# Two relational graph layers, then three mean-aggregating graph layers, with layer normalisation

A Trainium2 kernel in Tile, and a series of changes to it. Each change is traced through the code, then its result is given.

The kernel gathers source rows of 82500 edges by indirect DMA in 645 chunks of 128, scatters them through one-hot matmuls on TensorE, and applies relation weights held as fp16 high and low parts. Beside the first relational layer it counts edges into a dense matrix `AT`; beside the second it transposes `AT` block by block with `flip`. `finish_2` normalises each finished tile, projects it into `hl[0]` and stores its transpose in `hT`, while `early` and `early_self` already form parts of the first hidden layer and park them in `part_d` and `self_d`. The class `Steps` fixes the order in which this work is written; tile pools with a few slots per tag, and the dependencies traced between accesses, order the engines. After that, `Block` objects run the three hidden layers over column blocks of up to 512 nodes.

## The inputs

The reference program's inputs, by name, type and shape:

~~~text
x: float32 [2500, 256]
src: int32 [82500]
dst: int32 [82500]
edge_type_8: int32 [82500]
edge_weight1: float32 [82500, 1]
L0_gnn_basis: float32 [2, 8, 256, 256]
L0_gnn_coeff: float32 [2, 8, 8]
L0_gnn_bias: float32 [2, 256]
L1_gnn_W_in: float32 [256, 256]
L1_gnn_b_in: float32 [256]
L1_gnn_W_agg: float32 [3, 256, 256]
L1_gnn_W_self: float32 [3, 256, 256]
L1_gnn_b_hid: float32 [3, 256]
L1_gnn_W_out: float32 [256, 256]
L1_gnn_b_out: float32 [256]
~~~

## The kernel

This version passes the check below. Parts that the changes do not touch are left out, as marked.

~~~python
import math
from contextlib import ExitStack
import numpy as np
import concourse.bass as bass
import concourse.tile as tile
from concourse import mybir
from concourse._compat import with_exitstack
F32 = mybir.dt.float32
F16 = mybir.dt.float16
F8 = mybir.dt.float8e4
U8 = mybir.dt.uint8
I32 = mybir.dt.int32
AF = mybir.ActivationFunctionType
OP = mybir.AluOpType
AX = mybir.AxisListType
PSUM = bass.MemoryType.PSUM
DRAM = bass.MemoryType.DRAM
P = 128
N = 2500
E = 82500
D = 256
R = 8
B = 8
EPS = 1e-5
NCH = -(-E // P)
LAST = E - (NCH - 1) * P
NT = -(-N // P)
TRI = [(0, 7), (2, 12), (5, 16)]
QUI = [(0, 7), (2, 12), (5, 16), (9, 20), (12, 25)]
TW, QW = 16, 25
NTRI, NQUI = NCH // 3, NCH // 5
assert NTRI * 3 == NCH and NQUI * 5 == NCH
GT = 8
NG = -(-NTRI // GT)
NPAD = N + 28
DB = 512
NDB = -(-N // DB)
SC = 32.0
SW = 256.0
MARGIN = 4.8
GA = 15
SA = 8
GAP = 24
LAGA = 34
PARTS = [(0, 6), (6, 12), (12, 16)]
BATCH = [(320, 12), (442, 14), (584, 6)]
EARLY_SELF = [(j, o, 448 + 14 * (2 * j + o)) for j in range(3) for o in range(2)] + [(3, 0, 656), (3, 1, 659)]
def rows_of(t):
    return min(P, N - t * P)
def group_tiles():
    mean = E / N
    def dev(e):
        t = e / E
        return MARGIN * math.sqrt((E - N) * t * (1 - t)) + 40
    lo, hi = [], []
    for g in range(NG):
        e0, e1 = g * GT * 3 * P, min((g + 1) * GT * 3 * P, E) - 1
        lo.append(max(0, math.floor((e0 - dev(e0)) / mean) - 1) // P)
        hi.append((min(N, math.ceil((e1 + dev(e1)) / mean) + 2) - 1) // P)
    return lo, hi
TLO, THI = group_tiles()
NB = len(TRI) + len(QUI) + 1
NF = 2 * NT + 2 * NB + 3
def shape_constants():
    g = np.arange(NCH) // (GT * 3)
    crow = np.stack([np.array(TLO)[g] * P, np.array(THI)[g] * P])
    p = np.arange(P)
    ccol = np.concatenate([(p % TW)[:, None], (p[:, None] % 16 == np.arange(16)[None, :])], 1)
    cmax = np.array([b for _, b in TRI] + [b for _, b in QUI] + [P])
    cmin = np.array([a for a, _ in TRI] + [a for a, _ in QUI] + [0])
    return crow.astype(np.float32), ccol.astype(np.float32), np.concatenate([cmin, cmax]).astype(np.float32)
def bcast_rows(ap, n):
    return bass.AP(tensor=ap.tensor, offset=ap.offset, ap=[[0, P], [1, n]])
class Steps:
    def __init__(self):
        self.work = {}
        self.now = -1
    def at(self, step, fn, *args):
        assert step > self.now
        self.work.setdefault(step, []).append((fn, args))
    def run_until(self, step):
        while self.now < step:
            self.now += 1
            for fn, args in self.work.pop(self.now, ()):
                fn(*args)
def layernorm(nc, pool, y, n, eps):
    st = pool.tile([P, nc.vector.BN_STATS_DIM], F32, name="st")
    nc.vector.bn_stats(st[:n], y[:n])
    mv = pool.tile([P, nc.vector.BN_AGGR_DIM], F32, name="mv")
    nc.vector.bn_aggr(mv[:n], st[:n])
    sd = pool.tile([P, 1], F32, name="sd")
    nc.scalar.activation(sd[:n], mv[:n, 1:2], AF.Sqrt, bias=eps[:n])
    nc.vector.reciprocal(sd[:n], sd[:n])
    nc.vector.tensor_scalar(y[:n], y[:n], mv[:n, 0:1], sd[:n], op0=OP.subtract, op1=OP.mult)
def general(ctx, tc, x, srcT, dstT, etT, nrmT, basis, coeff, bias, w_in, b_in, w_agg, w_self, b_hid,
            w_out, b_out, out, x_d, h_d, x1_d):
    nc = tc.nc
    one = ctx.enter_context(tc.tile_pool(name="g_one", bufs=1))
    two = ctx.enter_context(tc.tile_pool(name="g_two", bufs=2))
    ps_s = ctx.enter_context(tc.tile_pool(name="g_ps_s", bufs=1, space=PSUM))
    ps_o = ctx.enter_context(tc.tile_pool(name="g_ps_o", bufs=1, space=PSUM))
    H = NT // 2
    iota = one.tile([P, H * P], F32, name="g_iota")
    nc.gpsimd.iota(iota, pattern=[[1, H * P]], base=0, channel_multiplier=0,
                   allow_small_or_imprecise_dtypes=True)
    iop = one.tile([P, 1], F32, name="g_iop")
    nc.gpsimd.iota(iop, pattern=[[0, 1]], base=0, channel_multiplier=1,
                   allow_small_or_imprecise_dtypes=True)
    ident = one.tile([P, P], F32, name="g_ident")
    nc.vector.tensor_scalar(ident, iota[:, :P], iop, None, op0=OP.is_equal)
    eps = one.tile([P, 1], F32, name="g_eps")
    nc.vector.memset(eps, EPS)
    zero = one.tile([P, 2 * D], F32, name="g_zero")
    nc.vector.memset(zero, 0.0)
    ones = one.tile([P, D], F32, name="g_ones")
    nc.vector.memset(ones, 1.0)
    src = one.tile([P, NCH], I32, name="g_src")
    nc.sync.dma_start(src, srcT)
    rel = one.tile([P, NCH], I32, name="g_rel")
    nc.sync.dma_start(rel, etT)
    dst_i = one.tile([P, NCH], I32, name="g_dsti")
    nc.sync.dma_start(dst_i, dstT)
    nrm = one.tile([P, NCH], F32, name="g_nrm")
    nc.sync.dma_start(nrm, nrmT)
    dst = one.tile([P, NCH], F32, name="g_dst")
    nc.vector.tensor_copy(dst, dst_i)
    srcf = one.tile([P, NCH], F32, name="g_srcf")
    nc.vector.tensor_copy(srcf, src)
    srcr = one.tile([P, NCH], I32, name="g_srcr")
    nc.vector.tensor_scalar(srcr, src, float(R), None, op0=OP.mult)
    nc.vector.tensor_add(rel, srcr, rel)
    W0 = one.tile([P, 2, 2, R, D], F32, name="g_W0")
    cb = one.tile([P, B, 2, R], F32, name="g_cb")
    for b in range(B):
        nc.sync.dma_start(cb[:, b], bcast_rows(coeff[16 * b], 2 * R).rearrange("p (l r) -> p l r", l=2))
    for l in range(2):
        for h in range(2):
            for b in range(B):
                bs = two.tile([P, D], F32, name="g_bs")
# ... lines 140 to 147 left out
    W1 = one.tile([P, len(mats), 2, D], F32, name="g_W1")
# ... lines 149 to 151 left out
    bb = one.tile([P, len(rows), D], F32, name="g_bb")
    for k, m in enumerate(rows):
        nc.sync.dma_start(bb[:, k], bcast_rows(m, D))
    deg = one.tile([P, NT], F32, name="g_deg")
    def transposed(y, n):
        pt = ps_o.tile([P, 2, P], F32, name="g_pt")
        for f in range(2):
            nc.tensor.transpose(pt[:, f, :n], y[:n, f * P:(f + 1) * P], ident[:n, :n])
        yT = two.tile([P, 2, P], F32, name="g_yT")
        nc.vector.tensor_copy(yT[:, :, :n], pt[:, :, :n])
        return yT
    def segment_sum(table, ix, seg, weights, finish):
        for half in range(2):
            acc = ps_s.tile([P, H // 2, 2 * D], F32, name="g_acc")
            for k in range(H // 2):
                nc.tensor.matmul(acc[:, k], zero[:, :P], zero, start=True, stop=False, skip_group_check=True)
            def chunk(c, n):
                m = two.tile([P, 3], F32, name="g_m")
# ... lines 170 to 175 left out
                if table is not None:
                    o = two.tile([P, 1], I32, name="g_o")
                    nc.vector.tensor_copy(o[:n], ix[:n, c])
                    v = two.tile([P, D], F32, name="g_v")
# ... lines 180 to 182 left out
                S = two.tile([P, H, P], F32, name="g_S")
# ... lines 184 to 193 left out
    def project(h):
        for t in range(NT):
            n = rows_of(t)
            y = two.tile([P, D], F32, name="g_y")
            nc.sync.dma_start(y[:n], h[t * P:t * P + n])
            yT = transposed(y, n)
            xr = two.tile([P, R, D], F32, name="g_xr")
            for r in range(0, R, 2):
                po = ps_o.tile([P, 2, D], F32, name="g_po")
# ... lines 203 to 207 left out
    def product(ins, n, b):
        po = ps_o.tile([P, D], F32, name="g_pm")
        for k, (yT, m) in enumerate(ins):
            for f in range(2):
                nc.tensor.matmul(po[:n], yT[:, f, :n], W1[:, m, f], start=(k + f == 0),
                                 stop=(k == len(ins) - 1 and f == 1))
        z = two.tile([P, D], F32, name="g_z")
        nc.vector.tensor_add(z[:n], po[:n], bb[:n, b])
        return z
    def end_rel(t, acc):
        n = rows_of(t)
        y = two.tile([P, D], F32, name="g_y")
# ... lines 220 to 224 left out
        xt = two.tile([P, D], F32, name="g_xt")
# ... lines 226 to 234 left out
    def end_degree(t, acc):
        nc.vector.tensor_scalar(deg[:, t:t + 1], acc[:, 0:1], 1.0, None, op0=OP.max)
    segment_sum(None, None, srcf, False, end_degree)
    nc.vector.reciprocal(deg, deg)
    def end_mean(t, acc):
        n = rows_of(t)
        y = two.tile([P, D], F32, name="g_y")
        nc.vector.tensor_scalar(y[:n], acc[:n], deg[:n, t:t + 1], None, op0=OP.mult)
        aT = transposed(y, n)
        xt = two.tile([P, D], F32, name="g_xt")
# ... lines 245 to 252 left out
        xt = two.tile([P, D], F32, name="g_xt")
# ... lines 254 to 260 left out
def gnn_kernel(ctx, tc, x, srcT, dstT, etT, nrmT, dst3, dst5, dst5q, dstk, crow, ccol, cbnd,
# ... lines 262 to 264 left out
    dram = ctx.enter_context(tc.tile_pool(name="dram", bufs=1, space=DRAM))
    wr_d = dram.tile([2, 2, R, D, D], F16, name="wr_d")
    h1_d = dram.tile([N, D], F32, name="h1_d")
    x1_d = dram.tile([N, D], F32, name="x1_d")
    h2_d = dram.tile([N, D], F32, name="h2_d")
    xr_d = dram.tile([N, R, D], F32, name="xr_d")
    part_d = dram.tile([NDB, 2, P, DB], F32, name="part_d")
    self_d = dram.tile([NDB, 2, P, DB], F32, name="self_d")
    ideg_d = dram.tile([1, N], F32, name="ideg_d")
    fl = ctx.enter_context(tc.tile_pool(name="fl", bufs=1, side="right"))
    ok = fl.tile([P, NF], F32, name="ok")
    bad = fl.tile([P, 1], I32, name="bad")
# ... lines 277 to 280 left out
    with tc.tile_pool(name="end", bufs=1) as end, tc.tile_pool(name="ps_end", bufs=1, space=PSUM) as ps_end:
        one = end.tile([P, P], F32, name="one")
        nc.vector.memset(one, 1.0)
        s = end.tile([P, 1], F32, name="s")
        nc.vector.reduce_sum(s, ok, axis=AX.X)
        ps = ps_end.tile([P, 1], F32, name="ps")
# ... lines 287 to 293 left out
def fast_path(ctx, tc, x, srcT, dstT, etT, nrmT, dst3, dst5, dst5q, dstk, crow, ccol, cbnd,
# ... lines 295 to 297 left out
    keep = ctx.enter_context(tc.tile_pool(name="keep", bufs=1, side="right"))
    AT = keep.tile([P, NT, NPAD], F8, name="AT")
# ... lines 300 to 302 left out
    const = ctx.enter_context(tc.tile_pool(name="const", bufs=1))
    l0 = ctx.enter_context(ExitStack())
    edge = l0.enter_context(tc.tile_pool(name="edge", bufs=1))
    idx = edge.tile([P, NCH], I32, name="idx")
    HEAD = 48
    nc.sync.dma_start(idx[:, :HEAD], srcT[:, :HEAD])
    ident = const.tile([P, P], F32, name="ident")
    iota = const.tile([P, P], F32, name="iota")
    nc.gpsimd.iota(iota, pattern=[[1, P]], base=0, channel_multiplier=0,
                   allow_small_or_imprecise_dtypes=True)
    iop = const.tile([P, 1], F32, name="iop")
    nc.gpsimd.iota(iop, pattern=[[0, 1]], base=0, channel_multiplier=1,
                   allow_small_or_imprecise_dtypes=True)
    ccs = const.tile([P, 17], F32, name="ccs")
    eps = const.tile([P, 1], F32, name="eps")
    ones = const.tile([P, P], F16, name="ones")
    id16 = const.tile([P, P], F16, name="id16")
    one_r = const.tile([1, P], F32, name="one_r")
    gpool = l0.enter_context(tc.tile_pool(name="gpool", bufs=GA + 2))
    spool = l0.enter_context(tc.tile_pool(name="spool", bufs=SA + 4))
    apool = l0.enter_context(tc.tile_pool(name="apool", bufs=2))
    rpool = l0.enter_context(tc.tile_pool(name="rpool", bufs=2))
    ps_a = l0.enter_context(tc.tile_pool(name="ps_a", bufs=2, space=PSUM))
    ps_t = l0.enter_context(tc.tile_pool(name="ps_t", bufs=1, space=PSUM))
    ps_acc = l0.enter_context(tc.tile_pool(name="ps_acc", bufs=3, space=PSUM))
    nrm = edge.tile([P, NCH], F32, name="nrm")
    key = edge.tile([P, NCH], F32, name="key")
    bk = edge.tile([P, NG], F32, name="bk")
    bias_r = edge.tile([1, 2, D], F32, name="bias_r")
    W = edge.tile([P, 2, 2, R, D], F16, name="W")
    l01 = ExitStack()
    build = l01.enter_context(tc.tile_pool(name="build", bufs=1))
    bwork = l01.enter_context(tc.tile_pool(name="bwork", bufs=8))
    ps_b = l01.enter_context(tc.tile_pool(name="ps_b", bufs=2, space=PSUM))
    iota16 = build.tile([P, NT * 13], F16, name="iota16")
    nc.gpsimd.iota(iota16, pattern=[[1, NT * 13]], base=0, channel_multiplier=0,
                   allow_small_or_imprecise_dtypes=True)
    sl = build.tile([P, NCH], F32, name="sl")
    keyA = build.tile([P, NCH], F32, name="keyA")
    bq = build.tile([1, NQUI], I32, name="bq")
    bmx = build.tile([P, NB], F32, name="bmx")
    bmn = build.tile([P, NB], F32, name="bmn")
    gathered = {}
    def gather(layer, c, table):
        n = P if c < NCH - 1 else LAST
        g = gpool.tile([P, D], F32, name="g")
        nc.gpsimd.indirect_dma_start(
            out=g[:n], out_offset=None, in_=table,
            in_offset=bass.IndirectOffsetOnAxis(ap=idx[:n, c:c + 1], axis=0))
        gathered[layer, c] = g
# ... lines 353 to 356 left out
    prep = prep_ctx.enter_context(tc.tile_pool(name="prep", bufs=1))
    ti = prep.tile([P, NCH], I32, name="ti")
    tj = prep.tile([P, NCH], I32, name="tj")
    tb = prep.tile([P, NCH], I32, name="tb")
    rel3 = prep.tile([P, NCH], F32, name="rel3")
    def keys(c0, c1):
        s = slice(c0, c1)
        nc.sync.dma_start(ti[:, s], dstT[:, s])
        nc.sync.dma_start(tb[:, s], bcast_rows(dst3[c0:c1], c1 - c0))
        nc.sync.dma_start(tj[:, s], etT[:, s])
        nc.sync.dma_start(nrm[:, s], nrmT[:, s])
        if c0:
            nc.sync.dma_start(idx[:, s], srcT[:, s])
    def keys_1(c0, c1):
        s = slice(c0, c1)
        nc.vector.tensor_sub(rel3[:, s], ti[:, s], tb[:, s])
        for j, (a, b) in enumerate(TRI):
            s = slice(c0 + j, c1, 3)
            nc.vector.tensor_scalar(key[:, s], tj[:, s], float(b - a), float(a), op0=OP.mult, op1=OP.subtract)
        s = slice(c0, c1)
        nc.vector.tensor_add(key[:, s], key[:, s], rel3[:, s])
# ... lines 378 to 386 left out
    cf = prep.tile([P, 2, R], F32, name="cf")
    nc.scalar.dma_start(cf.rearrange("p l r -> p (l r)"), coeff)
    mix = prep.tile([P, 2, R, 16], F32, name="mix")
    nc.vector.tensor_mul(mix, cf[:, :, :, None].to_broadcast([P, 2, R, 16]),
                         ccs[:, None, None, 1:17].to_broadcast([P, 2, R, 16]))
    def w_load(l, q):
        bs = prep.tile([P, 2, D], F32, name="bs", bufs=4)
        nc.sync.dma_start(bs, basis[l].rearrange("b (i k) o -> (b i) k o", k=16)[:, 2 * q:2 * q + 2])
        return bs
    def w_mix(l, q, bs, pool, name):
        wo = prep.tile([P, 2, 2, D], F16, name="wo", bufs=2)
        pw = pool.tile([P, 2, D], F32, name=name)
        nc.tensor.matmul(pw, mix[:, l].rearrange("p r i -> p (r i)"), bs, start=True, stop=True)
        nc.scalar.mul(wo[:, 0], pw, SW)
        nc.vector.scalar_tensor_tensor(wo[:, 1], pw, SW, wo[:, 0], op0=OP.mult, op1=OP.subtract)
        nc.scalar.dma_start(wr_d[l].rearrange("t r (i k) o -> (r i) t k o", k=16)[:, :, 2 * q:2 * q + 2], wo)
    def load_w(l):
        for t in range(2):
            for h in range(2):
                nc.sync.dma_start(W[:, t, h], wr_d[l, t, :, h * P:(h + 1) * P].rearrange("r p o -> p r o"))
    bss = [w_load(0, q) for q in range(4)]
    keys(HEAD, NCH)
    def w_first(q):
        w_mix(0, q, bss[q], ps_b, "pb")
        if q < 4:
            bss.append(w_load(0, q + 4))
        if q == 7:
            load_w(0)
    for q in range(8):
        steps.at(3 + 2 * q, w_first, q)
    tk = prep.tile([P, NG], I32, name="tk")
    def keys_2():
        keys_1(HEAD, NCH)
    def keys_3():
        nc.sync.dma_start(tk, dstk)
        nc.sync.dma_start(tb, bcast_rows(dst5, NCH))
        nc.sync.dma_start(bq, dst5q)
        nc.sync.dma_start(bias_r, bias[None])
    def keys_4():
        nc.vector.tensor_scalar(tj, idx, 127, None, op0=OP.bitwise_and)
        nc.vector.tensor_copy(sl, tj)
        nc.vector.tensor_scalar(tj, idx, 7, None, op0=OP.logical_shift_right)
        nc.vector.tensor_sub(rel3, ti, tb)
        for j, (a, b) in enumerate(QUI):
            s = slice(j, NCH, 5)
            nc.vector.tensor_scalar(keyA[:, s], tj[:, s], float(b - a), float(a), op0=OP.mult, op1=OP.subtract)
        nc.vector.tensor_add(keyA, keyA, rel3)
        nc.vector.tensor_copy(bk, tk)
        nc.vector.tensor_scalar(bk, bk, ccs[:, 0:1], None, op0=OP.add)
    def check_row(row):
        nc.sync.dma_start(tb if row is dst3 else tb.bitcast(F32), bcast_rows(row, NCH))
    def check(k, m, k_max=None, k_min=None):
        for j in range(m):
            v = rel3[:, j:NCH:m]
            if k_max is not False:
                nc.vector.tensor_reduce(bmx[:, k + j:k + j + 1], v, axis=AX.X, op=OP.max)
            if k_min is not False:
                nc.vector.tensor_reduce(bmn[:, k + j:k + j + 1], v, axis=AX.X, op=OP.min)
    def checks(k):
# ... lines 446 to 456 left out
        elif k == 3:
            nc.vector.tensor_sub(rel3, ti, tb.bitcast(F32))
            check(8, 1, k_min=False)
            bnd = prep.tile([P, 2 * NB], F32, name="bnd")
# ... lines 461 to 463 left out
    NZ = NT * NPAD // 4
    ZA = 16
    def zero(k):
        n = NZ // ZA
        nc.scalar.memzero(ATz[:, k * n:(k + 1) * n])
# ... lines 469 to 482 left out
    def count_hot(c):
        n = P if c < NCH - 1 else LAST
        a, b = QUI[c % 5]
        w = b - a
        ohs_[c] = ohs = bwork.tile([P, P], F16, name="ohs")
        nc.vector.tensor_scalar(ohs[:n], iota16[:n, :P], sl[:n, c:c + 1], None, op0=OP.is_equal)
        ohd_[c] = ohd = bwork.tile([P, NT * 13], F16, name="ohd")
        nc.vector.tensor_scalar(ohd[:n, :NT * w], iota16[:n, :NT * w], keyA[:n, c:c + 1], None, op0=OP.is_equal)
    def count_mm(c):
        n = P if c < NCH - 1 else LAST
        q, j = divmod(c, 5)
        a, b = QUI[j]
        if j == 0:
            pbs[q] = ps_b.tile([P, NT, QW], F32, name="pb")
        nc.tensor.matmul(pbs[q][:, :, a:b], ohs_.pop(c)[:n],
                         ohd_.pop(c)[:n, :NT * (b - a)].rearrange("p (s d) -> p s d", s=NT),
                         start=(j == 0), stop=(j == 4), skip_group_check=True)
    def count_add(q):
        v = nc.vector.value_load(bq[0:1, q:q + 1], min_val=0, max_val=N)
        s = ATu[:, :, bass.ds(v, QW)]
        nc.vector.tensor_add(s, s, pbs.pop(q))
    def count_at(c):
        late = c - (NCH - LAGA - 2)
        return c + LAGA if late < 0 else NCH + 12 + late // 2
# ... lines 507 to 517 left out
    def l0_layer(layer, s0, table, finalize):
        acc, agg, S_, psA_ = {}, {}, {}, {}
        def hot(c):
            n = P if c < NCH - 1 else LAST
            a, b = TRI[c % 3]
            S_[c] = S = spool.tile([P, R * 11], F32, name="S")
            nc.vector.tensor_scalar(S[:n, :R * (b - a)], iota[:n, :R * (b - a)], key[:n, c:c + 1],
                                    nrm[:n, c:c + 1], op0=OP.is_equal, op1=OP.mult)
        def scatter(c):
# ... lines 527 to 530 left out
            if k % GT == 0 and j == 0:
                agg[g] = apool.tile([P, 2, 2 * R, P], F16, name="agg")
            if bt == 0 and j == 0:
                psA_[bank] = ps_a.tile([P, 2 * R, 2 * TW], F32, name="psA")
            G, S = gathered.pop((layer, c)), S_.pop(c)
# ... lines 536 to 546 left out
        def transform(g, part, m, st):
            if part == 0:
                st["pt"] = ps_t.tile([P, D], F32, name="pt")
            for i in range(part * 4, part * 4 + 4):
                for q, t in ((0, 0), (0, 1), (1, 0)):
                    nc.tensor.matmul(st["pt"][:m], agg[g][:, q, i, :m], W[:, t, i // R, i % R],
                                     start=(i == 0 and q == t), stop=(i == 2 * R - 1 and q == 1))
            if part == 3:
                agg.pop(g)
        def select(g, m, st):
            for t in tiles_of[g]:
                st[t] = sel = rpool.tile([P, P], F32, name="sel", bufs=3)
                nc.vector.tensor_scalar(sel[:m], iota[:m], bk[:m, g:g + 1], -float(P * t),
                                        op0=OP.subtract, op1=OP.is_equal)
        def rows(g, m, st):
            st["rows"] = rpool.tile([P, D], F32, name="rows")
            nc.scalar.mul(st["rows"][:m], st["pt"][:m], 1.0 / (SC * SW))
        def begin(g):
            for t in tiles_of[g]:
                if g == first_group[t]:
                    acc[t] = ps_acc.tile([P, D], F32, name="acc")
                    nc.tensor.matmul(acc[t], one_r, bias_r[:, layer], start=True, stop=False)
        def spread(g, m, st):
            for t in tiles_of[g]:
                nc.tensor.matmul(acc[t], st[t][:m], st["rows"][:m], start=False, stop=(g == last_group[t]))
# ... lines 572 to 595 left out
    def finish_1(s, t, acc):
        n = rows_of(t)
        def a():
            h = rpool.tile([P, D], F32, name="rows")
            if t % 2:
                nc.scalar.activation(h[:n], acc.pop(t)[:n], AF.Relu)
            else:
                nc.vector.tensor_scalar(h[:n], acc.pop(t)[:n], 0.0, None, op0=OP.max)
            nc.sync.dma_start(h1_d[t * P:t * P + n], h[:n])
        steps.at(s, a)
        return s
# ... lines 607 to 612 left out
    hp = ctx.enter_context(tc.tile_pool(name="hp", bufs=1, side="right"))
    hl = [hp.tile([P, NT, 2, D], F16, name="hl0"), None]
    bh = hp.tile([P, 3, 2], F32, name="bh")
    hT = hp.tile([P, 2, 2, NT * P], F16, name="hT")
    Wm = hp.tile([P, 7, 2, 2, D], F16, name="Wm")
    l02 = ExitStack()
    env = {}
    def open_2():
        l01.close()
        env["one"] = l02.enter_context(tc.tile_pool(name="l02a", bufs=1))
        env["work"] = l02.enter_context(tc.tile_pool(name="work", bufs=2))
        env["ps_m"] = l02.enter_context(tc.tile_pool(name="ps_m", bufs=1, space=PSUM))
        env["ps_p"] = l02.enter_context(tc.tile_pool(name="ps_p", bufs=1, space=PSUM))
        env["Win"] = Win = env["one"].tile([P, 2, D], F32, name="Win")
        nc.sync.dma_start(Win, w_in.rearrange("(h p) o -> p h o", p=P))
        env["bin"] = bin_r = env["one"].tile([1, D], F32, name="bin_r")
        nc.sync.dma_start(bin_r, b_in[None])
        env["bo"] = bo_bc = env["one"].tile([P, D], F32, name="bo_bc")
        nc.sync.dma_start(bo_bc, bcast_rows(b_out, D))
    def layernorm(pool, y, n, okc, low):
        st = pool.tile([P, nc.vector.BN_STATS_DIM], F32, name="st")
        nc.vector.bn_stats(st[:n], y[:n])
        mv = pool.tile([P, nc.vector.BN_AGGR_DIM], F32, name="mv")
        nc.vector.bn_aggr(mv[:n], st[:n])
        sd = pool.tile([P, 1], F32, name="sd")
        nc.vector.tensor_scalar(ok[:n, okc:okc + 1], mv[:n, 1:2], 2.0 ** -10 if low else 1e30, None,
                                op0=OP.is_gt if low else OP.is_lt)
        def root():
            nc.scalar.activation(sd[:n], mv[:n, 1:2], AF.Sqrt, bias=eps[:n])
        def rest():
            nc.vector.reciprocal(sd[:n], sd[:n])
            nc.vector.tensor_scalar(y[:n], y[:n], mv[:n, 0:1], sd[:n], op0=OP.subtract, op1=OP.mult)
        return root, rest
    def finish_2(s, t, acc):
        n = rows_of(t)
        d0 = t * P
        st = {}
        def fetch():
            st["x"] = xt = env["work"].tile([P, D], F32, name="xt")
            nc.sync.dma_start(xt[:n], x[d0:d0 + n])
        def a():
            work = env["work"]
            st["y"] = y = work.tile([P, D], F32, name="y")
            nc.vector.tensor_add(y[:n], acc.pop(t)[:n], st["x"][:n])
            st["ln"] = layernorm(work, y, n, t, True)
        def a2():
            st["ln"][0]()
        def b():
            st["ln"][1]()
        def c():
            st["pT"] = pT = env["ps_m"].tile([P, 2, P], F32, name="pm")
            for f in range(2):
                nc.tensor.transpose(pT[:, f, :n], st["y"][:n, f * P:(f + 1) * P], ident[:n, :n])
        def d():
            st["xT"] = xT = env["work"].tile([P, 2, P], F32, name="xT")
            nc.scalar.copy(xT[:, :, :n], st["pT"][:, :, :n])
        def e():
            st["ph"] = ph = env["ps_m"].tile([P, D], F32, name="pm")
            nc.tensor.matmul(ph[:n], one_r[:, :n], env["bin"], start=True, stop=False)
            for f in range(2):
                nc.tensor.matmul(ph[:n], st["xT"][:, f, :n], env["Win"][:, f], start=False, stop=(f == 1))
        def f():
            nc.scalar.mul(hl[0][:n, t, 0], st["ph"][:n], SC)
        def g():
            nc.vector.scalar_tensor_tensor(hl[0][:n, t, 1], st["ph"][:n], SC, hl[0][:n, t, 0],
                                           op0=OP.mult, op1=OP.subtract)
        def turn():
            st["px"] = px = env["ps_m"].tile([P, 2, 2, P], F16, name="pm")
            for q in range(2):
                for f in range(2):
                    nc.tensor.transpose(px[:, q, f, :n], hl[0][:n, t, q, f * P:(f + 1) * P], id16[:n, :n])
        def turned():
            nc.scalar.copy(hT[:, :, :, d0:d0 + n], st["px"][:, :, :, :n])
        def end():
            nc.vector.tensor_add(st["y"][:n], st["y"][:n], env["bo"][:n])
            nc.sync.dma_start(x1_d[d0:d0 + n], st["y"][:n])
        for (t0, t1), (start, _) in zip(PARTS, BATCH):
            assert not t0 <= t < t1 or s + 12 < S1 + start, (t, s + 12 - S1)
        steps.at(s - 3, fetch)
        for k, fn in zip((0, 2, 3, 6, 7, 8, 10, 11, 12, 13, 14), (a, a2, b, c, d, e, f, g, end, turn, turned)):
            steps.at(s + k, fn)
        for j, _, start in EARLY_SELF:
            assert t // 4 != j or s + 14 < S1 + start, (t, s + 14 - S1)
        return s + 14
    def flip(i, j0):
        js = range(j0, min(j0 + 2, NT))
        ni, nj = rows_of(i), min(2 * P, N - j0 * P)
        px = env["ps_p"].tile([P, 2, 2, P], F32, name="pp")
        for k, j in enumerate(js):
            n = rows_of(j)
            nc.tensor.matmul(px[:n, 0, k, :ni], AT[:ni, i, j * P:j * P + n], id16[:ni, :ni], start=True, stop=True)
            if j != i:
                nc.tensor.matmul(px[:ni, 1, k, :n], AT[:n, j, i * P:i * P + ni], id16[:n, :n], start=True, stop=True)
        steps.at(steps.now + 1, flipped, i, j0, px)
    def flipped(i, j0, px):
        ni, nj = rows_of(i), min(2 * P, N - j0 * P)
        full = nj // P
        if full:
            nc.scalar.copy(AT[:, j0:j0 + full, i * P:i * P + ni], px[:, 0, :full, :ni], saturate=False)
        if nj % P:
            n = nj % P
            nc.scalar.copy(AT[:n, j0 + full, i * P:i * P + ni], px[:n, 0, full, :ni], saturate=False)
        o = P if i == j0 else 0
        if nj > o:
            nc.scalar.copy(AT[:ni, i, j0 * P + o:j0 * P + nj],
                           px[:ni, 1].rearrange("p k n -> p (k n)")[:, o:nj], saturate=False)
    def whole(i, k):
        n = NPAD // 2
        u = ATi[:, i, k * n // 4:(k + 1) * n // 4]
        if i == k == 0:
            env["bits"] = env["one"].tile([P, n // 4], I32, name="bits")
            env["deg"] = env["one"].tile([P, NT, 2], F32, name="deg")
            nc.vector.tensor_copy(env["bits"], u)
        else:
            nc.vector.tensor_tensor(env["bits"], env["bits"], u, op=OP.bitwise_or)
        nc.scalar.activation(AT[:, i, k * n:(k + 1) * n], ATu[:, i, k * n:(k + 1) * n], AF.Copy,
                             accum_out=env["deg"][:, i, k:k + 1], saturate=False)
    def degrees():
        bits, one = env["bits"], env["one"]
        nc.vector.tensor_scalar(bits, bits, 0xF0F0F0F0 - (1 << 32), None, op0=OP.bitwise_and)
        nc.vector.tensor_scalar(bits, bits, 0, None, op0=OP.is_equal)
        mn = one.tile([P, 1], F32, name="mn")
        nc.vector.tensor_reduce(mn, bits, axis=AX.X, op=OP.min)
        nc.vector.tensor_copy(ok[:, NF - 1:], mn)
        dg = one.tile([P, NT], F32, name="dg")
# ... lines 738 to 740 left out
        mx = one.tile([P, 1], F32, name="mx")
# ... lines 742 to 748 left out
    def early(b, u):
        j, h = divmod(u, 2)
        d0, w = j * DB, min(DB, N - j * DB)
        t0, t1 = PARTS[b]
        st = {}
        def mm(ts, first, last):
            if first:
                st["p"] = env["ps_p"].tile([P, DB], F32, name="pp")
                if b:
                    st["old"] = env["work"].tile([P, DB], F32, name="old")
                    nc.sync.dma_start(st["old"][:, :w], part_d[j, h, :, :w])
            for t in ts:
                for q in range(2):
                    nc.tensor.matmul(st["p"][:, :w], hl[0][:, t, q, h * P:(h + 1) * P], AT[:, t, d0:d0 + w],
                                     start=(t == t0 and q == 0), stop=(t == t1 - 1 and q == 1))
        def fin():
            new = st["old"] if b else env["work"].tile([P, DB], F32, name="old")
            if b:
                nc.vector.tensor_add(new[:, :w], st["p"][:, :w], new[:, :w])
            else:
                nc.vector.tensor_copy(new[:, :w], st["p"][:, :w])
            nc.sync.dma_start(part_d[j, h, :, :w], new[:, :w])
        s, gap = BATCH[b]
        s += S1 + u * gap
        half = (t0 + t1) // 2
        steps.at(s, mm, range(t0, half), True, False)
        steps.at(s + 1, mm, range(half, t1), False, True)
        steps.at(s + 3, fin)
    def weigh_part(pw, w, mat, mov, o, first, last):
        k = 0
        for f in range(2):
            for a, b in ((0, 0), (0, 1), (1, 0)):
                nc.tensor.matmul(pw[:, :w], mat[:, a, f, o * P:(o + 1) * P], mov[:, b, f],
                                 start=(first and k == 0), stop=(last and k == 5))
                k += 1
    def early_self(j, o):
        pw = env["ps_p"].tile([P, DB], F32, name="pp")
        weigh_part(pw, DB, Wm[:, 0], hT[:, :, :, j * DB:(j + 1) * DB], o, True, True)
        def out():
            sf = env["work"].tile([P, DB], F32, name="old")
            nc.vector.tensor_copy(sf, pw)
            nc.sync.dma_start(self_d[j, o], sf)
        steps.at(steps.now + 2, out)
    for j, o, start in EARLY_SELF:
        steps.at(S1 + start, early_self, j, o)
    steps.at(count_at(NCH - 1) + 6, open_2)
    def split_w(pool, name, m, dst, bufs=2):
        wt = pool.tile([P, 2 * D], F32, name=name, bufs=bufs).rearrange("p (h o) -> p h o", h=2)
        nc.sync.dma_start(wt, m.rearrange("(h p) o -> p h o", p=P))
        nc.scalar.mul(dst[:, 0], wt, SW)
        nc.vector.scalar_tensor_tensor(dst[:, 1], wt, SW, dst[:, 0], op0=OP.mult, op1=OP.subtract)
    def scale_bias():
        with nc.allow_non_contiguous_dma(reason="bias vectors by partition"):
            nc.sync.dma_start(bh, b_hid.rearrange("l (h p) -> p l h", p=P))
        nc.vector.tensor_scalar(bh, bh, SC, None, op0=OP.mult)
    steps.at(S1 + 42, scale_bias)
    for k, m in enumerate((w_self[0], w_agg[0], w_self[1], w_agg[1], w_self[2], w_agg[2], w_out)):
        steps.at(S1 + 110 + 28 * k, lambda k=k, m=m: split_w(env["work"], "old", m, Wm[:, k]))
    s = S1 + 16
    for i in range(NT):
        for k in range(2):
            steps.at(s, whole, i, k)
            s += 2
    steps.at(s, degrees)
    for i in range(NT):
        for j0 in range(i, NT, 2):
            steps.at(s, flip, i, j0)
            s += 2
    assert s <= S1 + BATCH[0][0]
    for b in range(len(PARTS)):
        for u in range(2 * NDB):
            early(b, u)
    load_w(1)
    for c in range(GA):
        gather(1, c, h1_d)
    hot, end2 = l0_layer(1, S1, h1_d, finish_2)
    for c in range(SA):
        hot(c)
    steps.run_until(max(end2, max(steps.work)))
    l02.close()
    l0.close()
    lp = ctx.enter_context(tc.tile_pool(name="lp", bufs=1))
    lw = ctx.enter_context(tc.tile_pool(name="lw", bufs=2))
    ps_g = ctx.enter_context(tc.tile_pool(name="ps_g", bufs=2, space=PSUM))
    ps_w = ctx.enter_context(tc.tile_pool(name="ps_w", bufs=2, space=PSUM))
    ps_x = ctx.enter_context(tc.tile_pool(name="ps_x", bufs=2, space=PSUM))
    hl[1] = lp.tile([P, NT, 2, D], F16, name="hl1")
    def weights(k):
        return Wm[:, k]
    class Block:
        def __init__(self, l, d0, w):
            self.l, self.d0, self.w = l, d0, w
            self.first = PARTS[-1][1] if l == 0 else 0
            self.tiles = range(d0 // P, -(-(d0 + w) // P))
        def fetch(self):
            w, d0 = self.w, self.d0
            self.idg = lw.tile([P, DB], F32, name="idg")
            nc.sync.dma_start(self.idg[:, :w], bcast_rows(ideg_d[0, d0:d0 + w], w))
            self.old = []
            if self.l == 0:
                for h in range(2):
                    old = lw.tile([P, DB], F32, name="tmp", bufs=5)
                    nc.sync.dma_start(old[:, :w], part_d[d0 // DB, h, :, :w])
                    self.old.append(old)
            self.selfs = []
            if self.l == 0 and w == DB:
                for o in range(2):
                    sf = lw.tile([P, DB], F32, name="sf", bufs=4)
                    nc.sync.dma_start(sf, self_d[d0 // DB, o])
                    self.selfs.append(sf)
            self.x1 = {}
        def fetch_x1(self):
            if self.l == 2:
                for t in self.tiles:
                    n = rows_of(t)
                    self.x1[t] = xr = lw.tile([P, DB], F32, name="tmp", bufs=5)[:, :D]
                    nc.sync.dma_start(xr[:n], x1_d[t * P:t * P + n])
        def aggregate(self, ss):
            if ss[0] == self.first:
                self.pg = ps_g.tile([P, 2, DB], F32, name="pg")
            for s in ss:
                k = rows_of(s)
                for h in range(2):
                    for q in range(2):
                        nc.tensor.matmul(self.pg[:, h, :self.w], hl[self.l % 2][:k, s, q, h * P:(h + 1) * P],
                                         AT[:k, s, self.d0:self.d0 + self.w],
                                         start=(s == self.first and q == 0), stop=(s == NT - 1 and q == 1))
        def mean(self):
            w = self.w
            self.agh = lw.tile([P, 2, 2, DB], F16, name="agh")
            ags = []
            for h in range(2):
                ags.append(lw.tile([P, DB], F32, name="ag"))
                ag = ags[h][:, :w]
                if self.old:
                    nc.vector.tensor_add(ag, self.pg[:, h, :w], self.old[h][:, :w])
                    nc.vector.tensor_mul(ag, ag, self.idg[:, :w])
                else:
                    nc.vector.tensor_mul(ag, self.pg[:, h, :w], self.idg[:, :w])
                nc.scalar.copy(self.agh[:, 0, h, :w], ag)
            for h in range(2):
                nc.vector.tensor_sub(self.agh[:, 1, h, :w], ags[h][:, :w], self.agh[:, 0, h, :w])
        def weigh(self, o):
            l, w, s = self.l, self.w, slice(self.d0, self.d0 + self.w)
            pw = ps_w.tile([P, DB], F32, name="pw")
            early = bool(self.selfs)
            if not early:
                weigh_part(pw, w, weights(2 * l), hT[:, :, :, s], o, True, False)
            weigh_part(pw, w, weights(2 * l + 1), self.agh[:, :, :, :w], o, early, True)
            h32 = lw.tile([P, DB], F32, name="h32")
            if early:
                nc.vector.tensor_add(h32, pw, self.selfs[o])
            nc.scalar.activation(h32[:, :w], (h32 if early else pw)[:, :w], AF.Relu, bias=bh[:, l, o:o + 1],
                                 scale=1.0 / SW)
            self.h32 = getattr(self, "h32", []) + [h32]
        def store_h(self):
            w, s = self.w, slice(self.d0, self.d0 + self.w)
            for o in range(2):
                nc.scalar.copy(hT[:, 0, o, s], self.h32[o][:, :w])
                nc.vector.tensor_sub(hT[:, 1, o, s], self.h32[o][:, :w], hT[:, 0, o, s])
        def turn(self, t):
            n = rows_of(t)
            if self.l < 2:
                px = ps_x.tile([P, 2, 2, P], F16, name="px")
                for q in range(2):
                    for f in range(2):
                        nc.tensor.transpose(px[:n, q, f], hT[:, q, f, t * P:t * P + n], id16)
                (nc.scalar.copy if t % 2 or self.l == 0 else nc.vector.tensor_copy)(
                    hl[(self.l + 1) % 2][:n, t], px[:n].rearrange("p q f n -> p q (f n)"))
                return
            px = ps_x.tile([P, D], F32, name="px")
            k = 0
            for f in range(2):
                for a, b in ((0, 0), (1, 0), (0, 1)):
                    nc.tensor.matmul(px[:n], hT[:, a, f, t * P:t * P + n], weights(6)[:, b, f],
                                     start=(k == 0), stop=(k == 5))
                    k += 1
            xr = self.x1[t]
            nc.vector.scalar_tensor_tensor(xr[:n], px[:n], 1.0 / (SC * SW), xr[:n], op0=OP.mult, op1=OP.add)
            for fn in layernorm(lw, xr, n, NT + t, False):
                fn()
            nc.sync.dma_start(out[t * P:t * P + n], xr[:n])
    blocks = [Block(l, d0, min(DB, N - d0)) for l in range(3) for d0 in range(0, N, DB)]
    blocks[-1:] = [Block(2, 2048, 256), Block(2, 2304, 128), Block(2, 2432, N - 2432)]
    blocks[0].fetch()
    def weigh_0(bl):
        bl.fetch_x1()
        bl.weigh(0)
    def weigh_1(bl):
        bl.weigh(1)
        bl.store_h()
    def follow(bl):
        return [lambda: weigh_0(bl), lambda: weigh_1(bl)] + [lambda t=t: bl.turn(t) for t in bl.tiles]
    first = blocks[:NDB]
    for j, bl in enumerate(first):
        blocks[j + 1].fetch()
        bl.aggregate(range(bl.first, NT))
        if j >= 3:
            for t in first[j - 3].tiles:
                first[j - 3].turn(t)
        bl.mean()
        if j >= 1:
# ... lines 951 to 954 left out
    for i in range(NDB, len(blocks)):
# ... lines 956 to 958 left out
        counts = after.get(len(side), [0] + [1] * 9)
        for k in range(NT // 2):
            bl.aggregate(range(2 * k, 2 * k + 2))
            for _ in range(counts[k]):
                if side:
                    side.pop(0)()
        assert not side
        bl.mean()
        side = follow(bl)
    for fn in side:
        fn()
_INS = ['L0_gnn_basis', 'L0_gnn_coeff', 'L0_gnn_bias', 'L1_gnn_W_in', 'L1_gnn_b_in', 'L1_gnn_W_agg',
        'L1_gnn_W_self', 'L1_gnn_b_hid', 'L1_gnn_W_out', 'L1_gnn_b_out']
def kernel(**inputs):
# ... lines 973 to 978 left out
    def give(name, a):
        a = np.ascontiguousarray(a)
        arrays[f"in_{name}_dram"] = a
        args.append(nc.dram_tensor(f"in_{name}_dram", a.shape, _mybir.dt.from_np(a.dtype), kind="ExternalInput").ap())
    def columns(name, fill):
        a = np.asarray(inputs[name]).reshape(E)
        if fill:
            a = np.concatenate([a, np.repeat(a[-1:], NCH * P - E)])
        else:
            a = np.pad(a, (0, NCH * P - E))
        return a.reshape(NCH, P)
# ... lines 990 to 1008 left out
    o = nc.dram_tensor("out_0_dram", (N, D), F32, kind="ExternalOutput").ap()
# ... lines 1010 to 1014 left out
~~~

## The check

Each version is built for the chip and then run in the instruction-level simulator with its race detector on. The run must end, and the outputs must be finite and agree with the reference within bounds. A version can fail by a data race (a PSUM bank conflict among them), a semaphore race, a deadlock, NaN or inf, wrong values, a read of memory that it has not written, or a refusal by the build. The simulator fills memory that was never written with NaN and refuses most reads of bytes that still belong to an earlier tile. Tile gives a tile its slot at its first write; tiles of one tag take their slots in the order in which the code first writes them, while other ready work may be reordered; a deadlock over slots is found when the kernel is built.

## Change 1, to the kernel above

~~~diff
--- before.py
+++ after.py
@@ -42,8 +42,8 @@
 SA = 8
 GAP = 24
 LAGA = 34
-PARTS = [(0, 6), (6, 12), (12, 16)]
-BATCH = [(320, 12), (442, 14), (584, 6)]
+PARTS = [(0, 6), (6, 12), (12, 16), (16, 18)]
+BATCH = [(320, 12), (442, 14), (584, 5), (635, 2)]
 EARLY_SELF = [(j, o, 448 + 14 * (2 * j + o)) for j in range(3) for o in range(2)] + [(3, 0, 656), (3, 1, 659)]
 def rows_of(t):
     return min(P, N - t * P)
@@ -751,18 +751,18 @@
         d0, w = j * DB, min(DB, N - j * DB)
         t0, t1 = PARTS[b]
         st = {}
+        def load():
+            st["old"] = env["work"].tile([P, DB], F32, name="old", bufs=5)
+            nc.sync.dma_start(st["old"][:, :w], part_d[j, h, :, :w])
         def mm(ts, first, last):
             if first:
                 st["p"] = env["ps_p"].tile([P, DB], F32, name="pp")
-                if b:
-                    st["old"] = env["work"].tile([P, DB], F32, name="old")
-                    nc.sync.dma_start(st["old"][:, :w], part_d[j, h, :, :w])
             for t in ts:
                 for q in range(2):
                     nc.tensor.matmul(st["p"][:, :w], hl[0][:, t, q, h * P:(h + 1) * P], AT[:, t, d0:d0 + w],
                                      start=(t == t0 and q == 0), stop=(t == t1 - 1 and q == 1))
         def fin():
-            new = st["old"] if b else env["work"].tile([P, DB], F32, name="old")
+            new = st["old"] if b else env["work"].tile([P, DB], F32, name="old", bufs=5)
             if b:
                 nc.vector.tensor_add(new[:, :w], st["p"][:, :w], new[:, :w])
             else:
@@ -771,9 +771,15 @@
         s, gap = BATCH[b]
         s += S1 + u * gap
         half = (t0 + t1) // 2
-        steps.at(s, mm, range(t0, half), True, False)
-        steps.at(s + 1, mm, range(half, t1), False, True)
-        steps.at(s + 3, fin)
+        if b:
+            steps.at(s - 2 if gap > 3 else s - 6, load)
+        if gap > 3:
+            steps.at(s, mm, range(t0, half), True, False)
+            steps.at(s + 1, mm, range(half, t1), False, True)
+            steps.at(s + 3, fin)
+        else:
+            steps.at(s, mm, range(t0, t1), True, True)
+            steps.at(s + 1, fin)
     def weigh_part(pw, w, mat, mov, o, first, last):
         k = 0
         for f in range(2):
@@ -785,7 +791,7 @@
         pw = env["ps_p"].tile([P, DB], F32, name="pp")
         weigh_part(pw, DB, Wm[:, 0], hT[:, :, :, j * DB:(j + 1) * DB], o, True, True)
         def out():
-            sf = env["work"].tile([P, DB], F32, name="old")
+            sf = env["work"].tile([P, DB], F32, name="old", bufs=5)
             nc.vector.tensor_copy(sf, pw)
             nc.sync.dma_start(self_d[j, o], sf)
         steps.at(steps.now + 2, out)
@@ -803,7 +809,7 @@
         nc.vector.tensor_scalar(bh, bh, SC, None, op0=OP.mult)
     steps.at(S1 + 42, scale_bias)
     for k, m in enumerate((w_self[0], w_agg[0], w_self[1], w_agg[1], w_self[2], w_agg[2], w_out)):
-        steps.at(S1 + 110 + 28 * k, lambda k=k, m=m: split_w(env["work"], "old", m, Wm[:, k]))
+        steps.at(S1 + 110 + 28 * k, lambda k=k, m=m: split_w(env["work"], "old", m, Wm[:, k], 5))
     s = S1 + 16
     for i in range(NT):
         for k in range(2):
~~~

This change adds a fourth early part for tiles 16 and 17, moves the read-back of `part_d` into its own `load` step ahead of the matmuls, and gives the "old" tag five buffers. Two things are to be checked: whether `hl[0]` tiles 16 and 17 are written before the units from `S1 + 635` read them, and whether five "old" slots serve every `load` issued ahead of `fin`.

`finish_2` runs `f` at `s + 10` and `g` at `s + 11`, which write both halves of an `hl[0]` tile. `zip(PARTS, BATCH)` now pairs `(16, 18)` with 635, so the assertion demands `s + 12 < S1 + 635` for tiles 16 and 17. By `group_tiles`, `TLO` passes tile 15 after group 22, whose last chunk is 551, and passes tile 17 after group 24, whose last chunk is 599. The kernel above meets 584 for tile 15, a margin of 33; 635 leaves 36. Both tiles are written before unit 0.

Unit u of the new part loads at 629 + 2u and adds at 636 + 2u. Its source in `part_d` was stored at 587 + 5u, which is earlier for all ten units. The load of unit 3 at 635 makes four live "old" tiles; `fin` of unit 0 at 636 precedes the load of unit 4 at 637. Unit 9 of the third part holds its tile from 627 to 632 beside two loads. `early_self` copies at 658 and 661, after the last `fin` at 654. The peak is four of five slots.

Verdict: it passes the check.

Result: the version passed the check.

## Change 2, on top of change 1

This one passes the check and is taken as given; a later change starts from it.

~~~diff
--- before.py
+++ after.py
@@ -43,8 +43,10 @@
 GAP = 24
 LAGA = 34
 PARTS = [(0, 6), (6, 12), (12, 16), (16, 18)]
-BATCH = [(320, 12), (442, 14), (584, 5), (635, 2)]
-EARLY_SELF = [(j, o, 448 + 14 * (2 * j + o)) for j in range(3) for o in range(2)] + [(3, 0, 656), (3, 1, 659)]
+BATCH = [[320 + 12 * u for u in range(10)], [442 + 14 * u for u in range(10)], [580 + 5 * u for u in range(10)],
+         [636, 638, 640, 642, 653, 656, 657, 658, 663, 668]]
+CLOSE = 634
+EARLY_SELF = [(j, o, 448 + 14 * (2 * j + o)) for j in range(3) for o in range(2)] + [(3, 0, 629), (3, 1, 632)]
 def rows_of(t):
     return min(P, N - t * P)
 def group_tiles():
@@ -686,7 +688,7 @@
         def end():
             nc.vector.tensor_add(st["y"][:n], st["y"][:n], env["bo"][:n])
             nc.sync.dma_start(x1_d[d0:d0 + n], st["y"][:n])
-        for (t0, t1), (start, _) in zip(PARTS, BATCH):
+        for (t0, t1), (start, *_) in zip(PARTS, BATCH):
             assert not t0 <= t < t1 or s + 12 < S1 + start, (t, s + 12 - S1)
         steps.at(s - 3, fetch)
         for k, fn in zip((0, 2, 3, 6, 7, 8, 10, 11, 12, 13, 14), (a, a2, b, c, d, e, f, g, end, turn, turned)):
@@ -756,7 +758,10 @@
             nc.sync.dma_start(st["old"][:, :w], part_d[j, h, :, :w])
         def mm(ts, first, last):
             if first:
-                st["p"] = env["ps_p"].tile([P, DB], F32, name="pp")
+                if steps.now > S1 + NCH + 4:
+                    st["p"] = ps_a.tile([P, 2 * R, 2 * TW], F32, name="psA").rearrange("p a b -> p (a b)")
+                else:
+                    st["p"] = env["ps_p"].tile([P, DB], F32, name="pp")
             for t in ts:
                 for q in range(2):
                     nc.tensor.matmul(st["p"][:, :w], hl[0][:, t, q, h * P:(h + 1) * P], AT[:, t, d0:d0 + w],
@@ -768,12 +773,12 @@
             else:
                 nc.vector.tensor_copy(new[:, :w], st["p"][:, :w])
             nc.sync.dma_start(part_d[j, h, :, :w], new[:, :w])
-        s, gap = BATCH[b]
-        s += S1 + u * gap
+        s = S1 + BATCH[b][u]
+        close = BATCH[b][u] >= CLOSE
         half = (t0 + t1) // 2
         if b:
-            steps.at(s - 2 if gap > 3 else s - 6, load)
-        if gap > 3:
+            steps.at(s - 5 if close else s - 2, load)
+        if not close:
             steps.at(s, mm, range(t0, half), True, False)
             steps.at(s + 1, mm, range(half, t1), False, True)
             steps.at(s + 3, fin)
@@ -791,7 +796,7 @@
         pw = env["ps_p"].tile([P, DB], F32, name="pp")
         weigh_part(pw, DB, Wm[:, 0], hT[:, :, :, j * DB:(j + 1) * DB], o, True, True)
         def out():
-            sf = env["work"].tile([P, DB], F32, name="old", bufs=5)
+            sf = env["work"].tile([P, DB], F32, name="sf", bufs=2)
             nc.vector.tensor_copy(sf, pw)
             nc.sync.dma_start(self_d[j, o], sf)
         steps.at(steps.now + 2, out)
~~~

## Change 3, on top of change 2

~~~diff
--- before.py
+++ after.py
@@ -861,12 +861,6 @@
                     old = lw.tile([P, DB], F32, name="tmp", bufs=5)
                     nc.sync.dma_start(old[:, :w], part_d[d0 // DB, h, :, :w])
                     self.old.append(old)
-            self.selfs = []
-            if self.l == 0 and w == DB:
-                for o in range(2):
-                    sf = lw.tile([P, DB], F32, name="sf", bufs=4)
-                    nc.sync.dma_start(sf, self_d[d0 // DB, o])
-                    self.selfs.append(sf)
             self.x1 = {}
         def fetch_x1(self):
             if self.l == 2:
@@ -902,15 +896,15 @@
         def weigh(self, o):
             l, w, s = self.l, self.w, slice(self.d0, self.d0 + self.w)
             pw = ps_w.tile([P, DB], F32, name="pw")
-            early = bool(self.selfs)
-            if not early:
-                weigh_part(pw, w, weights(2 * l), hT[:, :, :, s], o, True, False)
-            weigh_part(pw, w, weights(2 * l + 1), self.agh[:, :, :, :w], o, early, True)
+            k = 0
+            for mat, mov in ((2 * l, hT[:, :, :, s]), (2 * l + 1, self.agh[:, :, :, :w])):
+                for f in range(2):
+                    for a, b in ((0, 0), (0, 1), (1, 0)):
+                        nc.tensor.matmul(pw[:, :w], weights(mat)[:, a, f, o * P:(o + 1) * P], mov[:, b, f],
+                                         start=(k == 0), stop=(k == 11))
+                        k += 1
             h32 = lw.tile([P, DB], F32, name="h32")
-            if early:
-                nc.vector.tensor_add(h32, pw, self.selfs[o])
-            nc.scalar.activation(h32[:, :w], (h32 if early else pw)[:, :w], AF.Relu, bias=bh[:, l, o:o + 1],
-                                 scale=1.0 / SW)
+            nc.scalar.activation(h32[:, :w], pw[:, :w], AF.Relu, bias=bh[:, l, o:o + 1], scale=1.0 / SW)
             self.h32 = getattr(self, "h32", []) + [h32]
         def store_h(self):
             w, s = self.w, slice(self.d0, self.d0 + self.w)
@@ -924,7 +918,7 @@
                 for q in range(2):
                     for f in range(2):
                         nc.tensor.transpose(px[:n, q, f], hT[:, q, f, t * P:t * P + n], id16)
-                (nc.scalar.copy if t % 2 or self.l == 0 else nc.vector.tensor_copy)(
+                (nc.scalar.copy if t % 2 else nc.vector.tensor_copy)(
                     hl[(self.l + 1) % 2][:n, t], px[:n].rearrange("p q f n -> p q (f n)"))
                 return
             px = ps_x.tile([P, D], F32, name="px")
~~~

This change stops `Block` reading `self_d`, computes the self product inside `weigh` for every block, and lets VectorE copy even tiles in layer 0's `turn`. Two things are to be checked: whether `hT` still holds the block's layer input when `weigh` reads it, ahead of `store_h`, and whether the twelve matmuls into `pw` form one group adding the self and aggregate products once each.

`turned` fills `hT` for every tile, and `steps.run_until` has written all of that before the blocks begin. `weigh_0` calls `weigh(0)`; `weigh_1` calls `weigh(1)` and only then `store_h`, which overwrites `hT` in columns `d0:d0 + w` of its own block. Both halves `o` therefore read the layer input of those columns, and no other block of that layer writes them.

In `weigh`, `k` runs through two matrices, two `f` and three pairs, from 0 to 11. `start` is set at 0 only and `stop` at 11, in one `pw` of 512 fp32, a single 2 KiB bank. The Trainium skill's PSUM page says the first matmul clears the written bits over that bank and the following ones add. Six products take `weights(2 * l)` with `hT`, six take `weights(2 * l + 1)` with `agh`. Nothing reads `self_d` any more, so the self product enters once.

The changed copy in `turn` reads fp16 `px` from PSUM on VectorE, which the same page allows, and writes `hl[1]`, while layer 0 aggregates from `hl[0]`.

Verdict: it passes the check.

Result: the version passed the check.

## Change 4, to the kernel above

~~~diff
--- before.py
+++ after.py
@@ -676,24 +676,15 @@
         def g():
             nc.vector.scalar_tensor_tensor(hl[0][:n, t, 1], st["ph"][:n], SC, hl[0][:n, t, 0],
                                            op0=OP.mult, op1=OP.subtract)
-        def turn():
-            st["px"] = px = env["ps_m"].tile([P, 2, 2, P], F16, name="pm")
-            for q in range(2):
-                for f in range(2):
-                    nc.tensor.transpose(px[:, q, f, :n], hl[0][:n, t, q, f * P:(f + 1) * P], id16[:n, :n])
-        def turned():
-            nc.scalar.copy(hT[:, :, :, d0:d0 + n], st["px"][:, :, :, :n])
         def end():
             nc.vector.tensor_add(st["y"][:n], st["y"][:n], env["bo"][:n])
             nc.sync.dma_start(x1_d[d0:d0 + n], st["y"][:n])
         for (t0, t1), (start, _) in zip(PARTS, BATCH):
-            assert not t0 <= t < t1 or s + 12 < S1 + start, (t, s + 12 - S1)
+            assert not t0 <= t < t1 or s + 11 < S1 + start, (t, s + 11 - S1)
         steps.at(s - 3, fetch)
-        for k, fn in zip((0, 2, 3, 6, 7, 8, 10, 11, 12, 13, 14), (a, a2, b, c, d, e, f, g, end, turn, turned)):
+        for k, fn in zip((0, 1, 5, 6, 7, 9, 10, 11), (a, b, c, d, e, f, g, end)):
             steps.at(s + k, fn)
-        for j, _, start in EARLY_SELF:
-            assert t // 4 != j or s + 14 < S1 + start, (t, s + 14 - S1)
-        return s + 14
+        return s + 11
     def flip(i, j0):
         js = range(j0, min(j0 + 2, NT))
         ni, nj = rows_of(i), min(2 * P, N - j0 * P)
~~~

This change removes `turn`, `turned` and the `EARLY_SELF` assertion from `finish_2` and schedules `a`, `b`, `c`, `d`, `e`, `f`, `g` and `end` at closer offsets. Two things are to be checked: whether `hT` holds every tile's transposed layer input before `early_self` and `weigh` read it, and whether `root` has written `sd` before `rest` takes its reciprocal.

`turned` put each tile's transposed input into `hT`. Without it, `store_h` is the writer that remains, and a block reaches it after its own `weigh`. `early_self` multiplies `hT[:, :, :, j * DB:(j + 1) * DB]` from S1 + 448, before any of that. This fault is met second: `early_self` takes the single "pp" slot after the units from S1 + 320, whose matmuls read `hl[0]`, and `hl[0]` is computed from rows that `rest` has normalised.

`layernorm` creates `sd` and returns `root, rest`. Within it, `root` is what fills `sd` from the variance, and `a2` is the function that calls it, through `st["ln"][0]()`. The new list is `(a, b, c, d, e, f, g, end)`, without `a2`. So `b` at `s + 1` enters `rest`, and `nc.vector.reciprocal(sd[:n], sd[:n])` is the first access to `sd`, a read of bytes nobody wrote for it. The "work" pool opens after `l01.close()` gave back `build` and `bwork`, so those bytes still belong to a tile of a closed pool, such as `ohd`. The read of `sd` is refused.

Verdict: it reads memory that it has not written, or goes out of bounds.

Result: the version read memory that it had not written, or went out of bounds.

~~~text
RuntimeError: Attempt to read data for sbuf tensor sd_12945 (id: 2939) accessed memory that's potentially conflicting with
  - ohd_12180 (line 489, id: 2794)
~~~
